# A change to a kernel

A Trainium2 kernel in raw Bass. Each change is traced through the code before it is run; then its result is given, and at the end why.

## The inputs

The reference program's inputs, by name, type and shape:

~~~text
x: float32 [2, 2048, 512]
cond_8: float32 [2, 8]
L0_cond_weight: float32 [8, 512, 512]
L0_cond_mask: float32 [512, 512]
L0_cond_bias: float32 [512]
L0_ffn_w_gate: float32 [2048, 512]
L0_ffn_w_up: float32 [2048, 512]
L0_ffn_w_down: float32 [512, 2048]
~~~

## The kernel

This version passes the check below. Parts that the changes do not touch are left out, as marked.

~~~python
from contextlib import ExitStack
import concourse.bass as bass
from concourse import mybir
F32 = mybir.dt.float32
BF16 = mybir.dt.bfloat16
F16 = mybir.dt.float16
ALU = mybir.AluOpType
ACT = mybir.ActivationFunctionType
AX = mybir.AxisListType
P = 128
BATCH, SEQ, HID, INNER, G = 2, 2048, 512, 2048, 8
TILES = BATCH * SEQ // P
HALF = TILES // BATCH
KH = HID // P
CH = INNER // 512
# ... lines 16 to 21 left out
XSLOTS = 8
LATE = TILES - 2
# ... lines 24 to 28 left out
PAIR_END = LATE // 2
COND_C = 6
SUM_BANK = (7, 7, 7)
ROUND = 12582912.0
QMAX = 127.0
FLOOR = 1e-5
GATE, UP, MIX = 4, 0, 6
GA, GB, LAST = (4, 6, 0), (5, 7, 3), (6, 7, UP)
DOWN, UDOWN = 2, 3
GFIRST = 3
GROUPS = HALF - GFIRST
GSTEP = 2 * GFIRST
USTEP = 10
UFIRST = (USTEP - GSTEP) // 2
# ... lines 43 to 45 left out
NB = HID // 2
def cond_bank(t):
    return t % 8 if t < PLAIN or t >= LATE else 2 * ((t // 2 - 7) % 3) + t % 2
def tiles_read(t):
    return t + 1 if t < PLAIN else PLAIN + t - LATE + 1
def apart(j):
    return isinstance(j, int) and (j < UDOWN or j == PAIRS - 1)
def down_places(j):
    if apart(j):
        return (DOWN, slice(0, HID // 2)), (DOWN + 1 if j < UDOWN else GB[0], slice(0, HID // 2))
    return (DOWN, slice(0, HID // 2)), (DOWN, slice(HID // 2, HID))
def pair_banks(r):
    return cond_bank(2 * r), cond_bank(2 * r + 1)
KB = KI // 2
QBUF = 4
LOOP = range(3, 7)
def build(nc, xT, x, y_col, wcond, mask, bias, w_gate, w_up, w_down, out):
    with ExitStack() as ctx:
        def sb(name, shape, dt):
            return ctx.enter_context(nc.sbuf_tensor(name, shape, dt))
        def sem(name):
            return ctx.enter_context(nc.semaphore(name))
        tern_gate = sb("tern_gate", [P, CH, KH, 512], F16)
        tern_up = sb("tern_up", [P, CH, KH, 512], F16)
        tern_down = sb("tern_down", [P, KI, HID], F16)
        mask_sb = tern_down[:, :, :].rearrange("p a n -> p (a n)").bitcast(F32).rearrange("p (b k n) -> p b k n", b=BATCH, k=KH)
        w_bot = sb("w_bot", [P, BATCH, KH, HID], F32)
        qT = sb("qT", [P, TILES, KH, P], F16)
        xT_sb = sb("xT_sb", [P, XSLOTS, KH, P], F32)
        wc = sb("wc", [P, KH, BLOCKS, HID], F32)
# ... lines 76 to 81 left out
        prod = area[:, 0:4096].rearrange("p (b n) -> p b n", b=2)
        qsum = area[:, 4096:6144].bitcast(F16).rearrange("p (i k n) -> p i k n", i=4, k=KB)
        q2 = area[:, 6144:7168].bitcast(F16)
# ... lines 85 to 95 left out
        ushared = post[:, 3584:4096]
# ... lines 97 to 101 left out
        bias_sb = sb("bias_sb", [P, HID], F32)
# ... lines 103 to 113 left out
        h_unit = sb("h_unit", [P, TILES], F32)
        gate_unit = sb("gate_unit", [P, TILES], F32)
        up_step = sb("up_step", [P, TILES], F32)
        out_unit = sb("out_unit", [P, TILES], F32)
        step_inv = sb("step_inv", [P, TILES], F32)
        p_floor = sb("p_floor", [P, TILES], F32)
# ... lines 120 to 122 left out
        p_scale = sb("p_scale", [P, 2], F32)
# ... lines 124 to 130 left out
        ps = ctx.enter_context(nc.psum_tensor("ps", [P, 8, 512], F32))
        s_small = sem("s_small")
        s_bias = sem("s_bias")
        s_mask = [[sem(f"s_mask{b}_{k}") for k in range(KH)] for b in range(BATCH)]
        s_wc = [[sem(f"s_wc{k}_{i}") for i in range(4)] for k in range(KH)]
# ... lines 136 to 138 left out
        s_q2T = [sem(f"s_q2T{i}") for i in range(2)]
# ... lines 140 to 180 left out
        prod_ready = sem("prod_ready")
        part_ready = sem("part_ready")
        p_col = sem("p_col")
# ... lines 184 to 186 left out
        even_rounded = sem("even_rounded")
# ... lines 188 to 190 left out
        up_half_psum = sem("up_half_psum")
# ... lines 192 to 197 left out
        gc22_done = [sem(f"gc22_done{q}") for q in range(3)]
        gsilu_ready = [sem(f"gsilu_ready{q}") for q in range(2)]
# ... lines 200 to 207 left out
        unit_done = sem("unit_done")
        s_xtail = sem("s_xtail")
        s_last = sem("s_last")
        q2_ready = [sem(f"q2_ready{i}") for i in range(2)]
        down_psum = sem("down_psum")
        result_ready = sem("result_ready")
# ... lines 214 to 220 stand in the diff
                   tern_down[:, :].rearrange("p (a k) n -> p a (k n)", a=PIECES).bitcast(BF16)]
        terns = [tern_gate[:, :].rearrange("p c k n -> p c (k n)"), tern_up[:, :].rearrange("p c k n -> p c (k n)"),
                 tern_down[:, :].rearrange("p (a k) n -> p a (k n)", a=PIECES)]
        def pair_shared(r):
            return shared0[:, r % 2] if 2 * r < HALF else cond_shared_sb[:, r % 2]
        block = ctx.enter_context(nc.Block())
        @block.sync
        def _(sp):
# ... lines 229 to 254 left out
            sp.dma_start(bias_sb[:, :], bias.partition_broadcast(P)).then_inc(s_bias, 16)
# ... lines 256 to 258 left out
            for k in range(KH):
# ... lines 260 to 269 left out
            sp.wait_ge(mix_psum, 2 * KH)
# ... lines 271 to 300 left out
            def transpose_q2(t):
                if t >= QBUF:
                    sp.wait_ge(down_psum, 7 * ((t - QBUF) // 2 + 1))
                for half in range(2):
                    sp.wait_ge(q2_ready[half], t + 1)
                    sp.dma_start_transpose(q2T[:, t % QBUF, KB * half:KB * half + KB, :],
                                           q2[:, 1024 * half:1024 * half + 1024]).then_inc(s_q2T[half], 16)
            def store(t):
                par = t % 2
                sp.wait_ge(result_ready, t + 1)
                sp.dma_start(out[t], result[:, par]).then_inc(s_store[par], 16)
# ... lines 312 to 324 stand in the diff
                    for q in range(QSLOTS):
                        sp.wait_ge(s_qT[q], 16 * (TILES // QSLOTS))
                    for i in range(2):
                        sp.dma_start(x_tail[:, i], x[LATE + i]).then_inc(s_xtail, 16)
            transpose_q2(TILES - 1)
            store(LATE - 2)
            sp.wait_ge(last_ready, 1)
            sp.dma_start(out[LATE], h_sb[:, 0]).then_inc(s_last, 16)
            for half in range(2):
                cut = slice(NB * half, NB * half + NB)
                sp.wait_ge(last_ready, 2 + half)
                sp.dma_start(out[LATE + 1][:, cut], h_sb[:, 1, cut]).then_inc(s_last, 16)
# ... lines 337 to 340 left out
        def _(pool):
# ... lines 342 to 346 left out
            def combine_gate(q):
                combos, done = gcombo[q], gcombo_ready[q]
                pool.wait_ge(tern_done, PIECES)
                pool.wait_ge(cond_psum, LATE - 2 if q == 0 else LATE)
# ... lines 351 to 359 left out
            def combine_cond(b):
# ... lines 361 to 363 left out
                pool.wait_ge((w_bot0_ready, w_bot1_ready)[b], KH)
# ... lines 365 to 370 left out
            def apply_mask(k):
                pool.wait_ge(half_merged, 2 * k + 2)
                pool.wait_ge(s_mask[1][k], 16)
                nc.gpsimd.tensor_tensor(w_bot[:, 1, k], w_bot[:, 1, k], mask_sb[:, 1, k], ALU.mult).then_inc(w_bot1_ready, 1)
            def scale_piece(m, a):
                pool.wait_ge(mean_step, 3 * (m + 1))
                nc.gpsimd.tensor_scalar(raws[m][:, a], raws[m][:, a], w_inv[:, m:m + 1], ROUND, ALU.mult, ALU.add
                                        ).then_inc(scaled, 1)
            def pair_sum(r, i):
# ... lines 380 to 389 left out
                in0, in1, op = ((a21, a22, ALU.add), (sums[:, 0], a11, ALU.subtract), (a11, a21, ALU.subtract),
# ... lines 391 to 399 left out
            for k in range(KH):
# ... lines 401 to 425 left out
            def unit_of(t):
                pool.wait_ge(p_col, 3 * t + 1)
                nc.gpsimd.tensor_scalar(out_unit[:, t:t + 1], p_max[:, t % 2:t % 2 + 1], up_step[:, t:t + 1], w_mean[:, 2:3],
                                        ALU.mult, ALU.mult).then_inc(unit_done, 1)
            def finish_first(j):
# ... lines 431 to 433 left out
                nc.gpsimd.tensor_tensor(result[:, 0], result[:, 0], x_res[:, 0], ALU.add).then_inc(result_ready, 1)
            def scale_c22(j):
                pool.wait_ge(c22_done, j + 1)
                nc.gpsimd.tensor_scalar(result[:, 1, NB:HID], result[:, 1, NB:HID], out_unit[:, 2 * j + 1:2 * j + 2], 1.0,
                                        ALU.mult, ALU.mult).then_inc(c22_scaled, 1)
            def finish_second(j):
# ... lines 440 to 442 left out
                nc.gpsimd.tensor_tensor(result[:, 1], result[:, 1], x_res[:, 1], ALU.add).then_inc(result_ready, 1)
            def add_tiles(g, i):
                t0, t1, b = GSTEP + 2 * g, GSTEP + 2 * g + 1, g % 2
                a11, a12, a21, a22 = qT[:, t0, 0:2], qT[:, t0, 2:4], qT[:, t1, 0:2], qT[:, t1, 2:4]
                if i == 0:
                    if g == 0:
                        pool.wait_ge(cond_psum, TILES)
                        for q in range(QSLOTS):
                            pool.wait_ge(s_qT[q], 16 * ((LATE - 1 - q) // QSLOTS + 1))
                    if g == GROUPS - 1:
                        for q in range(QSLOTS):
                            pool.wait_ge(s_qT[q], 16 * (TILES // QSLOTS))
# ... lines 455 to 461 left out
                in0, in1, op = ((a21, a22, ALU.add), (gsum[:, b, 0], a11, ALU.subtract), (a11, a21, ALU.subtract),
                                (a12, gsum[:, b, 1], ALU.subtract))[i]
                nc.gpsimd.tensor_tensor(gsum[:, b, i], in0, in1, op).then_inc(gsum_ready, 1)
            def combine_up(k):
                b11, b12, b21, b22 = tern_up[:, 0, k], tern_up[:, 2, k], tern_up[:, 0, 2 + k], tern_up[:, 2, 2 + k]
                if k == 0:
                    pool.wait_ge(prod_ready, 4 * GSTEP)
# ... lines 469 to 476 left out
                b0 = 2 * j % QBUF
                pool.wait_ge(sum_ready, 2 * j + 2)
                pool.wait_ge(down_psum, 7 * j - 2)
                nc.gpsimd.tensor_tensor(qsum[:, 3], q2T[:, b0, KB:KI], qsum[:, 1], ALU.subtract).then_inc(sum3_ready, 1)
            def second_sum(j):
# ... lines 482 to 508 stand in the diff
                        add_tiles((t - GSTEP + 2) // 2, 0)
                        add_tiles((t - GSTEP + 2) // 2, 1)
                    if t >= 4:
                        finish_first((t - 4) // 2)
                else:
# ... lines 514 to 519 left out
                        finish_second((t - 5) // 2)
                if t in (GSTEP, GSTEP + 1):
                    combine_up(t - GSTEP)
                unit_of(t)
                if t == 1:
                    combine_gate(1)
# ... lines 526 to 534 stand in the diff
                finish_second((t - 5) // 2)
                unit_of(t)
                second_sum((t - 3) // 2)
                if t + 1 < TILES - 2:
                    add_tiles((t - GSTEP + 3) // 2, 0)
                    add_tiles((t - GSTEP + 3) // 2, 1)
# ... lines 541 to 549 stand in the diff
            scale_c22(PAIRS - 1)
            finish_second(PAIRS - 1)
        @block.scalar
        def _(act):
            def abs_sum_piece(m, a):
                act.wait_ge(s_raw[m][a], 16)
                if m == 2 and a == 0:
                    act.wait_ge(w_bot1_ready, KH)
# ... lines 558 to 560 left out
            def cond_convert(t):
# ... lines 562 to 564 left out
                nc.scalar.activation(q_sb[:, q], h_sb[:, slot], ACT.Copy, bias=-ROUND).then_inc(q_ready, 1)
            def cond_round(t):
                slot = t % HSLOTS
                act.wait_ge(h_col, 3 * t + 3)
                nc.scalar.activation(h_sb[:, slot], h_sb[:, slot], ACT.Copy, bias=ROUND, scale=h_inv[:, slot:slot + 1]
# ... lines 570 to 572 left out
            def seed_bias(r):
# ... lines 574 to 578 left out
                nc.scalar.activation(ps[:, pair_banks(r)[1], 0:NB], bias_sb[:, 0:NB], ACT.Copy).then_inc(cond_seeded, 1)
            def copy_first(r):
# ... lines 581 to 584 left out
                nc.scalar.activation(ps[:, b0, 0:NB], ps[:, b1, 0:NB], ACT.Copy).then_inc(cond_copied, 1)
            def scale_down(a):
                act.wait_ge(mean_step, 9)
                nc.scalar.activation(raws[2][:, a], raws[2][:, a], ACT.Copy, bias=ROUND, scale=w_inv[:, 2:3]).then_inc(scaled_down, 1)
            def pair_round(r, i):
# ... lines 590 to 592 left out
                nc.scalar.activation(h_sb[:, t % HSLOTS], ps[:, pair_banks(r)[i]], ACT.Copy, bias=ROUND, scale=h_inv[:, c:c + 1]
# ... lines 594 to 600 left out
            def silu_chunk(s, i):
# ... lines 602 to 605 left out
                if n >= 2:
                    act.wait_ge(prod_ready, n - 1)
                bank = (GATE, GATE + 1)[i % 2] if s < GSTEP - 1 else GB[i % 2]
                nc.scalar.activation(silu[:, n % 2], ps[:, bank], ACT.Silu, scale=unit_column(s)).then_inc(silu_ready, 1)
            def copy_gshared(g, q):
                act.wait_ge(group_psum[q], 7 * g + 1)
                if g > 0:
                    act.wait_ge(gc22_done[q], g)
                nc.scalar.activation(gshared[:, q], ps[:, GA[q]], ACT.Copy).then_inc(gshared_copied[q], 1)
            def copy_ushared(n):
                act.wait_ge(group_psum[2], 7 * n + 1)
                if n > 0:
                    act.wait_ge(gc22_done[2], n)
# ... lines 619 to 625 stand in the diff
                if g == 0:
                    act.wait_ge(silu_ready, 4 * GSTEP)
                nc.scalar.activation(ps[:, GB[q]], ps[:, GA[q]], ACT.Copy).then_inc(gseed_copied[q], 1)
            def silu_block(g, q, i):
                s = GSTEP + 2 * g
                if s + i // 2 == HALF:
# ... lines 632 to 634 left out
                else:
                    act.wait_ge(gc22_done[q], g + 1)
                if g > 0 or i >= 2:
                    act.wait_ge(prod_ready, 4 * s + q + (-3, -1, 1, 3)[i])
                source = (ps[:, GB[q]], ps[:, GB[q]], ps[:, GA[q]], gc22[:, q])[i]
                nc.scalar.activation(gsilu[:, q, i % 2], source, ACT.Silu, scale=unit_column(s + i // 2)
                                     ).then_inc(gsilu_ready[q], 1)
            def round_tile(t, par):
# ... lines 643 to 652 stand in the diff
                else:
                    act.wait_ge(last_rounded, half + 1)
                if t > 0:
                    act.wait_ge(s_q2T[half], 16 * t)
                nc.scalar.activation(q2[:, 1024 * half:1024 * half + 1024], prod[:, par, 1024 * half:1024 * half + 1024],
                                     ACT.Copy, bias=-ROUND).then_inc(q2_ready[half], 1)
            def copy_shared(j):
# ... lines 660 to 662 left out
                bank, cut = down_places(j)[1]
                nc.scalar.activation(shared, ps[:, bank, cut], ACT.Copy).then_inc(shared_copied, 1)
            def copy_seed(j):
                act.wait_ge(down_psum, 7 * j + 2)
                act.wait_ge(shared_copied, j + 1)
                (abank, acut), (bank, cut) = down_places(j)
                nc.scalar.activation(ps[:, bank, cut], ps[:, abank, acut], ACT.Copy).then_inc(seed_copied, 1)
            def scale_c11(j):
# ... lines 671 to 674 left out
                bank, cut = down_places(j)[1]
                nc.scalar.activation(result[:, 0, 0:NB], ps[:, bank, cut], ACT.Copy, scale=out_unit[:, 2 * j:2 * j + 1]
                                     ).then_inc(c11_out, 1)
            def scale_c12(j):
# ... lines 679 to 682 left out
                bank, cut = down_places(j)[1]
                nc.scalar.activation(result[:, 0, NB:HID], ps[:, bank, cut], ACT.Copy, scale=out_unit[:, 2 * j:2 * j + 1]
                                     ).then_inc(c12_out, 1)
            def scale_c21(j):
# ... lines 687 to 690 left out
                nc.scalar.activation(result[:, 1, 0:NB], ps[:, DOWN, 0:NB], ACT.Copy, scale=out_unit[:, 2 * j + 1:2 * j + 2]
                                     ).then_inc(c21_out, 1)
            def odd_step(s):
                j = (s - 3) // 2 if s >= 3 else None
                g = (s - GSTEP) // 2 if s >= GSTEP else None
                nxt = (s + 1 - GSTEP) // 2 if GSTEP - 1 <= s < TILES - 1 else None
# ... lines 697 to 720 left out
                if s < GSTEP - 1:
                    convert(s - 1, 0, 0)
                    silu_chunk(s, 3)
                    convert(s - 1, 0, 1)
                    if j is not None:
                        copy_seed(j)
                else:
                    copy_seed(j)
                    convert(s - 1, 0, 0)
                if s == 1:
                    cond_round(LATE)
            def even_step(s):
# ... lines 733 to 744 left out
                if g is not None:
                    convert(s - 2, 0, 1)
# ... lines 747 to 754 left out
                if s > 0:
                    convert(s - 1, 1, 0)
                if j is not None:
                    scale_c12(j)
                if s > 0:
                    convert(s - 1, 1, 1)
                if g is None:
                    silu_chunk(s, 3)
                if s == 2:
                    cond_round(LATE + 1)
            def odd_half_step(s):
# ... lines 766 to 770 left out
                for q in range(2):
                    copy_gshared(nxt, q)
                copy_ushared(nxt - UFIRST)
                copy_shared(j)
                for q in range(2):
# ... lines 776 to 788 stand in the diff
                for q in range(2):
                    silu_block(g, q, 0)
                round_tile(s - 1, 1)
                scale_c11(j)
                for q in range(2):
                    silu_block(g, q, 1)
                convert(s - 1, 1, 0)
                convert(s - 1, 1, 1)
                scale_c12(j)
            for i in range(4):
                nc.scalar.dma_start(wc[:, 0, 2 * i:2 * i + 2], wcond[0, :, 2 * i:2 * i + 2]).then_inc(s_wc[0][i], 16)
            act.wait_ge(s_small, 16)
            nc.scalar.activation(warm[:, :], y_sb[:, 0:1], ACT.Silu)
            act.wait_ge(half_ready, 1)
            for k in range(KH):
                act.wait_ge(mix_psum, 2 * k + 1)
                for b in range(BATCH):
                    nc.scalar.activation(w_bot[:, b, k], ps[:, MIX], ACT.Copy, scale=half_on[:, b:b + 1]
# ... lines 807 to 845 left out
            for s in range(0, USTEP, 2):
                even_step(s)
                if s + 1 < USTEP - 1:
                    odd_step(s + 1)
            for s in range(USTEP - 1, TILES - 2, 2):
# ... lines 851 to 854 left out
            for half in range(2):
                convert(TILES - 1, 1, half)
            scale_c12(PAIRS - 1)
            scale_c21(PAIRS - 1)
            act.wait_ge(result_ready, LATE)
            nc.scalar.dma_start(out[LATE - 1], result[:, 1]).then_inc(s_store[1], 16)
        @block.vector
        def _(dve):
            def mix_weights():
                dve.wait_ge(ident_ready, 1)
                nc.vector.tensor_reduce(fold[:, :], ident[:, :].rearrange("p (g m) -> p m g", m=T16), AX.X, ALU.add
                                        ).then_inc(fold_ready, 1)
                nc.vector.tensor_reduce(half_on[:, :], ident[:, :].rearrange("p (c h m) -> p h c m", h=2, m=T16), AX.XY,
                                        ALU.add).then_inc(half_ready, 1)
                dve.wait_ge(s_small, 16)
                dve.wait_ge(fold_ready, 1)
                for i, b in enumerate((0, 1, 0)):
                    nc.vector.tensor_scalar(mix_w[:, T16 * i:T16 * i + T16], fold[:, :], y_sb[:, b:b + 1], None, ALU.mult
                                            ).then_inc(mix_w_ready, 1)
                dve.wait_ge(half_ready, 1)
            def merge_halves(k):
                for b in range(BATCH):
                    dve.wait_ge(mix_psum, 2 * k + 2)
                    dve.wait_ge(half_copied, 2 * k + b + 1)
                    nc.vector.scalar_tensor_tensor(out=w_bot[:, b, k], in0=ps[:, MIX + 1], scalar=half_on[:, 1 - b:2 - b],
                                                   in1=w_bot[:, b, k], op0=ALU.mult, op1=ALU.add).then_inc(half_merged, 1)
                    if b == 0:
                        apply_mask(k)
            def apply_mask(k):
                dve.wait_ge(half_merged, 2 * k + 1)
                dve.wait_ge(s_mask[0][k], 16)
                nc.vector.tensor_tensor(w_bot[:, 0, k], w_bot[:, 0, k], mask_sb[:, 0, k], ALU.mult).then_inc(w_bot0_ready, 1)
            def weight_mean(m):
                dve.wait_ge(abs_all_done, m + 1)
                nc.vector.tensor_reduce(w_mean[:, 3:4], ps[:, SUM_BANK[m], 0:PIECES], AX.X, ALU.add).then_inc(mean_step, 1)
                dve.wait_ge(mean_step, 3 * m + 1)
                nc.vector.tensor_scalar(w_mean[:, m:m + 1], w_mean[:, 3:4], 1.0 / (HID * INNER), FLOOR, ALU.mult, ALU.max
# ... lines 892 to 894 left out
            def ternary_piece(m, a):
# ... lines 896 to 900 left out
                nc.vector.tensor_scalar(terns[m][:, a], raws[m][:, a], -ROUND, 1.0, ALU.add, ALU.min).then_inc(clipped, 1)
                dve.wait_ge(clipped, n + 1)
                nc.vector.tensor_scalar(terns[m][:, a], terns[m][:, a], -1.0, None, ALU.max).then_inc(tern_done, 1)
            def cond_tile(t):
# ... lines 905 to 908 left out
                nc.vector.tensor_tensor(h_sb[:, slot], ps[:, cond_bank(t)], bias_sb[:, :], ALU.add).then_inc(h_ready, 1)
# ... lines 910 to 913 left out
                nc.vector.tensor_scalar(h_unit[:, t:t + 1], h_max[:, slot:slot + 1], FLOOR, 1.0 / QMAX, ALU.max, ALU.mult
# ... lines 915 to 917 left out
            def bias_difference():
                dve.wait_ge(s_bias, 16)
                nc.vector.tensor_tensor(bias_diff[:, :], bias_sb[:, NB:HID], bias_sb[:, 0:NB], ALU.subtract
                                        ).then_inc(bias_diff_ready, 1)
            def pair_share(r):
                dve.wait_ge(bias_diff_ready, 1)
                if r == PAIR0:
                    dve.wait_ge(w_bot1_ready, KH)
                dve.wait_ge(cond_shared, r - PAIR0 + 1)
                nc.vector.tensor_tensor(pair_shared(r), ps[:, COND_C, 0:NB], bias_diff[:, :], ALU.add
                                        ).then_inc(cond_shared_out, 1)
            def pair_seed(r):
# ... lines 930 to 932 left out
                nc.vector.tensor_tensor(ps[:, b0, NB:HID], ps[:, b1, 0:NB], pair_shared(r), ALU.add).then_inc(cond_summed, 1)
            def pair_c22(r):
# ... lines 935 to 937 left out
                nc.vector.tensor_tensor(ps[:, b1, NB:HID], ps[:, b1, 0:NB], pair_shared(r), ALU.add).then_inc(cond_c22, 1)
            def pair_largest(r):
# ... lines 940 to 946 left out
                for i in range(2):
                    nc.vector.tensor_scalar(h_unit[:, 2 * r + i:2 * r + i + 1], h_max[:, c + i:c + i + 1], FLOOR, 1.0 / QMAX,
                                            ALU.max, ALU.mult).then_inc(h_col, 1)
                dve.wait_ge(h_col, 6 * r + 4)
                nc.vector.reciprocal(h_inv[:, c:c + 2], h_unit[:, 2 * r:2 * r + 2]).then_inc(h_col, 2)
            def unit_step(half, i):
                cut = slice(HALF * half, HALF * half + HALF)
                if i == 0:
                    dve.wait_ge(mean_step, 6)
                    dve.wait_ge(h_col, 3 * HALF * (half + 1))
                    nc.vector.tensor_scalar(gate_unit[:, cut], h_unit[:, cut], w_mean[:, 0:1], None, ALU.mult
                                            ).then_inc(units_ready, 1)
                if i == 1:
                    nc.vector.tensor_scalar(up_step[:, cut], h_unit[:, cut], w_mean[:, 1:2], 1.0 / QMAX, ALU.mult, ALU.mult
                                            ).then_inc(units_ready, 1)
                if i == 2:
                    dve.wait_ge(units_ready, 4 * half + 2)
                    nc.vector.reciprocal(step_inv[:, cut], up_step[:, cut]).then_inc(units_ready, 1)
                if i == 3:
                    dve.wait_ge(units_ready, 4 * half + 3)
                    nc.vector.tensor_scalar(p_floor[:, cut], step_inv[:, cut], FLOOR / QMAX, None, ALU.mult
# ... lines 968 to 970 left out
            def add_blocks(j, i, b0, b1):
# ... lines 972 to 974 left out
                if i == 0:
                    for half in range(2):
                        dve.wait_ge(s_q2T[half], 32 * j + 32)
# ... lines 978 to 981 left out
                in0, in1, op = ((a21, a22, ALU.add), (qsum[:, 0], a11, ALU.subtract), (a11, a21, ALU.subtract),
# ... lines 983 to 985 left out
            def sum_seed(j):
# ... lines 987 to 989 left out
                bank, cut = down_places(j)[1]
                nc.vector.tensor_tensor(ps[:, bank, cut], ps[:, DOWN, 0:NB], shared, ALU.add).then_inc(seed_summed, 1)
            def sum_c22(j):
# ... lines 993 to 996 left out
                nc.vector.tensor_tensor(result[:, 1, NB:HID], ps[:, DOWN, 0:NB], shared, ALU.add).then_inc(c22_done, 1)
            def finish_last(i, c=None):
# ... lines 999 to 1002 left out
                dve.wait_ge(unit_done, TILES)
                nc.vector.scalar_tensor_tensor(out=h_sb[:, i, lo:hi], in0=ps[:, bank, 0:hi - lo], scalar=column(out_unit, LATE + i),
                                               in1=x_tail[:, i, lo:hi], op0=ALU.mult, op1=ALU.add).then_inc(last_ready, 1)
            def product(s, par, i, g=None, n=None):
# ... lines 1007 to 1009 left out
                else:
                    dve.wait_ge(gsilu_ready[i % 2], 4 * g + 2 * par + i // 2 + 1)
                    source = gsilu[:, i % 2, i // 2]
                up = ps[:, GB[2] if isinstance(s, int) and s == USTEP - 1 and i == 2 else UP + i % 2]
                if n is None:
                    dve.wait_ge(up_psum, 4 * s + i + 1)
                elif i % 2 == 1:
                    dve.wait_ge(up_half_psum, 2 * s + i // 2 + 1 - 2 * USTEP)
                    if isinstance(s, int) and s == TILES - 1 and i == 3:
# ... lines 1019 to 1025 stand in the diff
                if i % 2 == 0 and not (isinstance(s, int) and s < 2):
                    dve.wait_ge(q2_ready[i // 2], s - 1)
                nc.vector.tensor_tensor(prod[:, par, 512 * i:512 * i + 512], up, source, ALU.mult
                                        ).then_inc(prod_ready, 1)
            def sum_gseed(g, q):
                dve.wait_ge(group_psum[q], 7 * g + 4)
                dve.wait_ge(gshared_copied[q], g + 1)
                dve.wait_ge(gsilu_ready[q], 4 * g + 1)
                nc.vector.tensor_tensor(ps[:, GB[q]], ps[:, GA[q]], gshared[:, q], ALU.add).then_inc(gseed_summed[q], 1)
            def sum_gc22(g, q):
                first = isinstance(g, int) and g == 0
                dve.wait_ge(group_psum[q], 7 * g + 5)
                if not first:
                    dve.wait_ge(gsilu_ready[q], 4 * g)
                nc.vector.tensor_tensor(gc22[:, q], ps[:, GA[q]], gshared[:, q], ALU.add).then_inc(gc22_done[q], 1)
            def sum_useed(n):
                dve.wait_ge(group_psum[2], 7 * n + 4)
                dve.wait_ge(gshared_copied[2], n + 1)
                dve.wait_ge(prod_ready, 8 * n + 4 * USTEP + 1)
# ... lines 1045 to 1051 stand in the diff
                                        ).then_inc(part_ready, 2)
            def largest(s, par, i, lo, hi):
                dve.wait_ge(prod_ready, 4 * s + hi)
                nc.vector.tensor_reduce(p_part[:, par, i:i + 1], prod[:, par, 512 * lo:512 * hi], AX.X, ALU.max,
                                        apply_absolute_value=True).then_inc(part_ready, 1)
            def step(s, par, late=None, j=None, b0=0, g=None):
# ... lines 1058 to 1065 left out
                last = isinstance(s, int) and s == TILES - 1
# ... lines 1067 to 1072 left out
                if j is not None and par == 1:
                    add_blocks(j, 1, b0, b1)
                    if not (isinstance(s, int) and s == USTEP - 1):
# ... lines 1076 to 1093 left out
            def half_step(s, par, j, b0, g, n):
                last = isinstance(s, int) and s == TILES - 1
# ... lines 1096 to 1105 left out
                if last:
                    product(s, par, 2, g, n)
                if par == 1:
                    add_blocks(j, 1, b0, b0 + 1)
                else:
                    sum_seed(j)
# ... lines 1112 to 1120 stand in the diff
                if par == 0:
                    sum_c22(j)
                    largest(s, par, 1, 2, 4)
                elif last:
                    largest(s, par, 1, 3, 4)
                else:
                    largest_of_all(s, par)
                find_scale(s, par, last or par == 0)
            def find_scale(s, par, two=True):
# ... lines 1130 to 1132 left out
                nc.vector.tensor_scalar(p_max[:, par:par + 1], p_part[:, par, 0:1], p_part[:, par, 1:2] if two else column(p_floor, s),
                                        column(p_floor, s), ALU.max, ALU.max).then_inc(p_col, 1)
                dve.wait_ge(p_col, 3 * s + 1)
                nc.vector.reciprocal(p_inv[:, par:par + 1], p_max[:, par:par + 1]).then_inc(p_col, 1)
                dve.wait_ge(p_col, 3 * s + 2)
                nc.vector.tensor_scalar(p_scale[:, par:par + 1], p_inv[:, par:par + 1], QMAX, None, ALU.mult
                                        ).then_inc(p_col, 1)
            def round_last():
                dve.wait_ge(p_col, 3 * TILES)
                for half in range(2):
                    cut = prod[:, 1, 1024 * half:1024 * half + 1024]
                    nc.vector.tensor_scalar(cut, cut, p_scale[:, 1:2], ROUND, ALU.mult, ALU.add).then_inc(last_rounded, 1)
            mix_weights()
            for k in range(KH):
# ... lines 1147 to 1180 left out
            step(1, 1, LATE)
            step(2, 0, LATE + 1)
            step(3, 1, j=0, b0=0)
            for s in range(4, USTEP):
                step(s, s % 2, j=(s - 4 + s % 2) // 2, b0=(s - 4 + s % 2) % QBUF,
                     g=(s - GSTEP) // 2 if s >= GSTEP else None)
                if s < 8:
                    unit_step(1, s - 4)
                if s == 7:
# ... lines 1190 to 1196 stand in the diff
                half_step(4 * u + 3, 1, 2 * u, 0, 2 * u + 1 - GFIRST, 2 * u + 1 - USTEP // 2)
            for s in range(4 * LOOP[-1] + 4, TILES):
                half_step(s, s % 2, (s - 4 + s % 2) // 2, (s - 4 + s % 2) % QBUF, (s - GSTEP) // 2, (s - USTEP) // 2)
            round_last()
            add_blocks(PAIRS - 1, 3, (LATE - 2) % QBUF, (LATE - 1) % QBUF)
            sum_seed(PAIRS - 1)
            add_blocks(PAIRS - 1, 2, (LATE - 2) % QBUF, (LATE - 1) % QBUF)
# ... lines 1204 to 1208 left out
        def _(pe):
            def cond_products(t, ks):
                for k in ks:
                    ins = nc.tensor.matmul(ps[:, cond_bank(t)], xT_sb[:, t % XSLOTS, k], w_bot[:, t // HALF, k],
                                           start=(k == 0), stop=(k == KH - 1))
                    if k == KH - 1:
                        ins.then_inc(cond_psum, 1)
            def mix_products(k):
# ... lines 1217 to 1219 left out
                for half in range(2):
                    for c in range(4):
                        if half == 0:
                            pe.wait_ge(s_wc[k][c], 16)
                        ins = nc.tensor.matmul(ps[32 * c:32 * c + 32, MIX + half], mix_w[:, T16 * half:T16 * half + 32],
                                               wc[:, k, 2 * c + half], start=True, stop=True)
                    ins.then_inc(mix_psum, 1)
# ... lines 1227 to 1232 left out
            def tile_of(t, k):
                return qT[:, t, k] if isinstance(t, int) else qT[:, bass.ds(t, 1), k].rearrange("p a n -> p (a n)")
            def gate_chunk(s, i):
# ... lines 1236 to 1238 left out
                if s == GSTEP - 1:
                    bank = GB[i % 2]
                    if i == 0:
                        pe.wait_ge(silu_ready, 4 * s)
                    if i == 1:
                        pe.wait_ge(h_ready, tiles_read(TILES - 1))
                for k in range(KH):
                    ins = nc.tensor.matmul(ps[:, bank], tile_of(s, k), tern_gate[:, i, k], start=(k == 0), stop=(k == KH - 1))
                ins.then_inc(gate_psum, 1)
            def up_chunk(s, i):
                if not (isinstance(s, int) and s == 0 and i < 2):
                    pe.wait_ge(prod_ready, 4 * s + i - 1)
                bank = UP + i % 2
                if isinstance(s, int) and s == USTEP - 1 and i == 2:
                    bank = GB[2]
                    pe.wait_ge(c12_out, UDOWN)
                for k in range(KH):
                    ins = nc.tensor.matmul(ps[:, bank], tile_of(s, k), tern_up[:, i, k], start=(k == 0), stop=(k == KH - 1))
                ins.then_inc(up_psum, 1)
            def half_chunk(s, i):
                final = isinstance(s, int) and s == TILES - 1 and i == 3
                pe.wait_ge(prod_ready, 4 * s - 1 if final else 4 * s + i - 1)
                for k in range(KH):
                    ins = nc.tensor.matmul(ps[:, GB[2] if final else UP + 1], tile_of(s, k), tern_up[:, i, k], start=(k == 0), stop=(k == KH - 1))
                ins.then_inc(up_half_psum, 1)
            def chunk(s, i):
                gate_chunk(s, i)
                up_chunk(s, i)
            def group_product(g, q, i, t0, b):
                n = g if q < 2 else g - UFIRST
                first = isinstance(n, int) and n == 0
                if i == 0:
                    if q == 2:
                        if first:
                            pe.wait_ge(ucombo_ready, 8)
                        pe.wait_ge(prod_ready, 4 * t0 - 3)
                    elif first:
                        pe.wait_ge(gcombo_ready[q], 8)
                        pe.wait_ge(h_ready, tiles_read(TILES - 1))
                        pe.wait_ge(silu_ready, 4 * GSTEP - 4)
                    else:
                        pe.wait_ge(gsilu_ready[q], 4 * g - 1)
# ... lines 1281 to 1286 left out
                if i == 6:
                    pe.wait_ge(gc22_done[q], n + 1)
                if i in (0, 3, 4, 5):
                    pe.wait_ge(gsum_ready, 4 * g + (1, 0, 0, 2, 4, 3)[i])
                bank = (GA, GA, GB, GA, GA, GB, GA)[i][q]
                for k in range(2):
                    if i in (1, 2, 6):
                        tile = tile_of(t0 + (1 if i == 6 else 0), k + (0 if i == 1 else 2))
# ... lines 1295 to 1299 left out
                    else:
                        weight = (ucombo[0][:, k], tern_up[:, 0, k], tern_up[:, 0, 2 + k], ucombo[1][:, k], ucombo[2][:, k],
                                  tern_up[:, 2, 2 + k], ucombo[3][:, k])[i]
                    ins = nc.tensor.matmul(ps[:, bank], tile, weight, start=(i < 2 and k == 0), stop=(k == 1),
                                           skip_group_check=(i >= 2))
                ins.then_inc(group_psum[q], 1)
            def down_product(j, i, b0, b1):
# ... lines 1307 to 1313 left out
                if i == 0 and isinstance(j, int) and j == PAIRS - 1:
                    pe.wait_ge(gsilu_ready[0], 4 * GROUPS - 2)
# ... lines 1316 to 1325 left out
                if i in (1, 2):
                    pe.wait_ge(s_q2T[i - 1], 32 * j + 16)
                if i == 6:
                    pe.wait_ge(s_q2T[1], 32 * j + 32)
# ... lines 1330 to 1335 left out
                bank, cut = down_places(j)[(1, 0, 1, 0, 1, 0, 0)[i]]
                for k in range(KB):
# ... lines 1338 to 1341 left out
                    ins = nc.tensor.matmul(ps[:, bank, cut], tile, weight, start=(i < (2 if apart(j) else 1) and k == 0), stop=(k == KB - 1),
                                           skip_group_check=(i >= (2 if apart(j) else 1)))
                ins.then_inc(down_psum, 1)
            def down_plain(t, half):
                pe.wait_ge(s_q2T[half], 16 * t + 16)
                for k in range(KB * half, KB * half + KB):
                    ins = nc.tensor.matmul(ps[:, LAST[0]], q2T[:, t % QBUF, k], tern_down[:, k], start=(k == 0),
                                           stop=(k == KI - 1))
                if half == 1:
                    ins.then_inc(plain_psum, 1)
            def down_cut(t, half, c):
                pe.wait_ge(s_q2T[half], 16 * t + 16)
                if half == 0 and c == 0:
                    pe.wait_ge(prod_ready, 4 * TILES)
                for k in range(KB * half, KB * half + KB):
                    ins = nc.tensor.matmul(ps[:, LAST[1 + c], 0:NB], q2T[:, t % QBUF, k],
                                           tern_down[:, k, NB * c:NB * c + NB], start=(k == 0), stop=(k == KI - 1))
                if half == 1:
                    ins.then_inc(plain_psum, 1)
# ... lines 1361 to 1363 left out
            for k in range(1, KH):
# ... lines 1365 to 1367 left out
            early_products(KH - 1, range(FIRST, EARLY))
# ... lines 1369 to 1377 left out
            def pair_product(r, i):
# ... lines 1379 to 1404 left out
                for k in range(2):
# ... lines 1406 to 1409 left out
                    ins = nc.tensor.matmul(place, tile, weight, start=(i == 0 and k == 0), stop=(k == 1),
                                           skip_group_check=(i > 0))
                if i == 0:
                    ins.then_inc(cond_shared, 1)
                if i == 1:
                    ins.then_inc(cond_first, 1)
                if i == 3:
                    ins.then_inc(cond_u2, 1)
                if i == 4:
                    ins.then_inc(cond_u3, 1)
                if i == 6:
                    ins.then_inc(cond_psum, 2)
            for t in range(EARLY, SEEDED):
                pe.wait_ge(s_xT[t % XSLOTS], 16 * (t // XSLOTS + 1))
                if t == MIX:
                    pe.wait_ge(half_copied, 2 * KH)
                if t == MIX + 1:
                    pe.wait_ge(half_merged, 2 * KH)
                cond_products(t, range(KH))
            for r in range(PAIR0, PAIR_END):
                if r == HALF // 2:
                    pe.wait_ge(w_bot1_ready, KH)
# ... lines 1432 to 1446 left out
            for s in range(3):
                if s < 2:
                    pe.wait_ge(s_qT[s], 16)
                else:
                    for q in range(QSLOTS):
                        pe.wait_ge(s_qT[q], 16 * ((LATE - 1 - q) // QSLOTS + 1))
                if s == 0:
                    pe.wait_ge(tern_done, PIECES)
                    pe.wait_ge(h_rounded, LATE - 4)
# ... lines 1456 to 1460 left out
                    pe.wait_ge(h_rounded, LATE - 2)
                for c in range(CH):
# ... lines 1463 to 1467 left out
                    if (s, c) in LATE_SLICES:
                        i, k = LATE_SLICES[s, c]
                        t = LATE + i
# ... lines 1471 to 1475 left out
            pe.wait_ge(h_rounded, LATE)
            def step(s, odd, j, b0, g, gb):
                first = isinstance(j, int) and j == 0
                for i in range(CH):
# ... lines 1480 to 1491 left out
                    if odd:
# ... lines 1493 to 1496 left out
                        if i >= 1 and g is not None:
                            for q in range(3 if isinstance(s, int) and s == USTEP - 1 else 2):
# ... lines 1499 to 1534 left out
                    for q in range(3):
                        group_product(g + 1, q, 2, s + 1, 1 - gb)
            step(3, 1, 0, 0, None, 0)
            for s in range(4, USTEP):
                g = (s - GSTEP) // 2
                step(s, s % 2, (s - 4 + s % 2) // 2, (s - 4 + s % 2) % QBUF, g if s >= GSTEP - 1 else None, g % 2)
# ... lines 1541 to 1547 stand in the diff
                odd_half_step(4 * u + 3, 2 * u, 0, 2 * u + 1 - GFIRST, 1 - GFIRST % 2)
            for q in range(QSLOTS):
                pe.wait_ge(s_qT[q], 16 * (TILES // QSLOTS))
            for s in range(4 * LOOP[-1] + 4, TILES):
                g = (s - GSTEP) // 2
                (even_half_step, odd_half_step)[s % 2](s, (s - 4 + s % 2) // 2, (s - 4 + s % 2) % QBUF,
                                                       g if s < TILES - 1 else None, g % 2)
            b0 = (LATE - 2) % QBUF
            down_product(PAIRS - 1, 2, b0, b0 + 1)
            down_product(PAIRS - 1, 3, b0, b0 + 1)
            for half in range(2):
                down_plain(LATE, half)
            down_product(PAIRS - 1, 4, b0, b0 + 1)
            down_product(PAIRS - 1, 5, b0, b0 + 1)
            for c in range(2):
                down_cut(LATE + 1, 0, c)
            down_product(PAIRS - 1, 6, b0, b0 + 1)
            for c in range(2):
                down_cut(LATE + 1, 1, c)
def kernel(x, cond_8, L0_cond_weight, L0_cond_mask, L0_cond_bias, L0_ffn_w_gate, L0_ffn_w_up, L0_ffn_w_down):
# ... lines 1568 to 1573 left out
    tiles = x.reshape(TILES, P, HID)
    swap = np.arange(P) ^ T16
    xT = tiles.reshape(TILES, P, KH, P).transpose(0, 3, 2, 1)
    xT = np.concatenate([xT[:HALF], xT[HALF:][:, swap]])
    mask = np.asarray(L0_cond_mask).reshape(HID, KH, P).transpose(2, 1, 0)
    arrays = {
# ... lines 1580 to 1582 left out
        "wcond": a(np.asarray(L0_cond_weight).reshape(G, HID, KH, BLOCKS, T16).transpose(2, 0, 4, 3, 1).reshape(KH, P, BLOCKS, HID)),
        "mask": a(np.stack([mask, mask[swap]])),
        "bias": a(np.asarray(L0_cond_bias)),
        "w_gate": a(np.asarray(L0_ffn_w_gate).reshape(CH, 512, KH, P).transpose(0, 3, 2, 1).reshape(PIECES, P, 2048)),
        "w_up": a(np.asarray(L0_ffn_w_up).reshape(CH, 512, KH, P).transpose(0, 3, 2, 1).reshape(PIECES, P, 2048)),
# ... lines 1588 to 1591 left out
    out = nc.dram_tensor("out", (TILES, P, HID), F32, kind="ExternalOutput").ap()
# ... lines 1593 to 1595 left out
~~~

## The check

Each version is built for the chip and then run in the instruction-level simulator with its race detector on. The run must end, and the outputs must be finite and agree with the reference within bounds. A version can fail by a data race, a semaphore race, a deadlock, NaN or inf, wrong values, a read of memory that it has not written, or a refusal by the build. The simulator fills memory that was never written with NaN and refuses most reads of bytes that still belong to an earlier tile. The race detector takes semaphore waits and drains, with what follows from them, as order. Queue order serves between TensorE's matmuls and transposes, except in the row-tile case below; on another engine it does not order a compute instruction's write after an earlier compute instruction's read, whatever the distance. It also counts as data races, when nothing orders them, two engines on one PSUM bank and 32-partition quadrant, reads included; two matmuls from different row tiles of one tiling mode into one bank and quadrant; and two Pool instructions in which different Q7 cores both read or both write the same 16 partitions, the cores being counted from each operand's start partition. A wait on an engine's compute instruction covers its earlier compute instructions. Most reads of SBUF or PSUM bytes last written under another tensor's name are refused, padding included.

## Change 1, to the kernel above

~~~diff
--- before.py
+++ after.py
@@ -214,7 +214,6 @@
         plain_psum = sem("plain_psum")
         last_ready = sem("last_ready")
         last_rounded = sem("last_rounded")
-        tail_rounded = sem("tail_rounded")
         raws = [raw_a, raw_b, raw_a]
         abs_out = [tern_gate[:, :].rearrange("p c k n -> p c (k n)").bitcast(BF16),
                    tern_up[:, :].rearrange("p c k n -> p c (k n)").bitcast(BF16),
@@ -312,13 +311,13 @@
                 if t + 2 < LATE:
                     sp.dma_start(x_res[:, par], x[t + 2]).then_inc(s_xres[par], 16)
             for s in range(1, TILES):
+                if s % 2 == 0 or s < 5 or s >= USTEP - 1:
+                    transpose_q2(s - 1)
                 if s % 2 == 1 and s >= 5:
                     store(s - 5)
-                    if s == TILES - 1:
+                    store(s - 4)
+                    if s < USTEP - 1:
                         transpose_q2(s - 1)
-                    store(s - 4)
-                if s < TILES - 1:
-                    transpose_q2(s - 1)
                 if s in (2, 3):
                     transpose_q(LATE + s - 2)
                 if s == 4:
@@ -482,27 +481,14 @@
                 b0 = 2 * j % QBUF
                 pool.wait_ge(down_psum, 7 * j - 1)
                 nc.gpsimd.tensor_tensor(qsum[:, 2], q2T[:, b0, 0:KB], q2T[:, b0 + 1, 0:KB], ALU.subtract).then_inc(sum2_ready, 1)
-            def round_even(t):
+            def round_even(t, half):
                 pool.wait_ge(p_col, 3 * t + 3)
-                nc.gpsimd.tensor_scalar(prod[:, 0], prod[:, 0], p_scale[:, 0:1], ROUND, ALU.mult, ALU.add).then_inc(even_rounded, 1)
+                cut = prod[:, 0, 1024 * half:1024 * half + 1024]
+                nc.gpsimd.tensor_scalar(cut, cut, p_scale[:, 0:1], ROUND, ALU.mult, ALU.add).then_inc(even_rounded, 1)
             def convert_even(t):
-                pool.wait_ge(even_rounded, (t - USTEP) // 2 + 2)
-                for half in range(2):
-                    cut = slice(1024 * half, 1024 * half + 1024)
-                    pool.wait_ge(s_q2T[half], 16 * t)
-                    nc.gpsimd.tensor_scalar(q2[:, cut], prod[:, 0, cut], -ROUND, 1.0, ALU.add, ALU.mult).then_inc(q2_ready[half], 1)
-            def round_first_half(t):
-                pool.wait_ge(p_col, 3 * t + 3)
-                cut = prod[:, 0, 0:1024]
-                nc.gpsimd.tensor_scalar(cut, cut, p_scale[:, 0:1], ROUND, ALU.mult, ALU.add).then_inc(even_rounded, 1)
-            def convert_half(t, half):
-                if half == 0:
-                    pool.wait_ge(even_rounded, (t - USTEP) // 2 + 2)
-                else:
-                    pool.wait_ge(tail_rounded, 1)
-                pool.wait_ge(s_q2T[half], 16 * t)
-                cut = slice(1024 * half, 1024 * half + 1024)
-                nc.gpsimd.tensor_scalar(q2[:, cut], prod[:, 0, cut], -ROUND, 1.0, ALU.add, ALU.mult).then_inc(q2_ready[half], 1)
+                pool.wait_ge(even_rounded, t - USTEP + 4)
+                pool.wait_ge(s_q2T[1], 16 * t)
+                nc.gpsimd.tensor_scalar(q2[:, 1024:2048], prod[:, 0, 1024:2048], -ROUND, 1.0, ALU.add, ALU.mult).then_inc(q2_ready[1], 1)
             for t in range(USTEP - 1):
                 if t % 2 == 0:
                     if GSTEP - 2 <= t:
@@ -526,9 +512,10 @@
                 if t == 2:
                     combine_gate(0)
             for t in range(USTEP - 1, TILES - 1, 2):
-                round_even(t - 1)
+                round_even(t - 1, 0)
+                round_even(t - 1, 1)
+                convert_even(t - 1)
                 scale_c22((t - 5) // 2)
-                convert_even(t - 1)
                 add_tiles((t - GSTEP + 1) // 2, 3)
                 add_tiles((t - GSTEP + 1) // 2, 2)
                 third_sum((t - 3) // 2)
@@ -541,9 +528,9 @@
                 finish_first((t - 3) // 2)
                 unit_of(t + 1)
             scale_c22(PAIRS - 2)
-            round_first_half(LATE)
-            for half in range(2):
-                convert_half(LATE, half)
+            round_even(LATE, 0)
+            round_even(LATE, 1)
+            convert_even(LATE)
             finish_second(PAIRS - 2)
             unit_of(TILES - 1)
             finish_first(PAIRS - 1)
@@ -619,7 +606,7 @@
                 nc.scalar.activation(ushared, ps[:, GA[2]], ACT.Copy).then_inc(gshared_copied[2], 1)
             def copy_useed(n):
                 act.wait_ge(group_psum[2], 7 * n + 2)
-                act.wait_ge(prod_ready, 4 * (USTEP - 1) + 3 if n == 0 else 4 * (USTEP + 2 * n - 2) + 3)
+                act.wait_ge(prod_ready, 4 * (USTEP + 2 * n - 1) + 3)
                 nc.scalar.activation(ps[:, GB[2]], ps[:, GA[2]], ACT.Copy).then_inc(gseed_copied[2], 1)
             def copy_gseed(g, q):
                 act.wait_ge(group_psum[q], 7 * g + 2)
@@ -643,10 +630,10 @@
                 act.wait_ge(p_col, 3 * t + 3)
                 nc.scalar.activation(prod[:, par], prod[:, par], ACT.Copy, bias=ROUND, scale=p_scale[:, par:par + 1]
                                      ).then_inc(p_rounded, 1)
-            def round_half(t, half):
-                act.wait_ge(p_col, 3 * t + 3)
-                cut = prod[:, t % 2, 1024 * half:1024 * half + 1024]
-                nc.scalar.activation(cut, cut, ACT.Copy, bias=ROUND, scale=p_scale[:, t % 2:t % 2 + 1]).then_inc(tail_rounded, 1)
+            def convert_even(t):
+                act.wait_ge(even_rounded, t - USTEP + 3)
+                act.wait_ge(s_q2T[0], 16 * t)
+                nc.scalar.activation(q2[:, 0:1024], prod[:, 0, 0:1024], ACT.Copy, bias=-ROUND).then_inc(q2_ready[0], 1)
             def convert(t, par, half):
                 if t < TILES - 1:
                     act.wait_ge(p_rounded, t + 1 if t < USTEP - 2 else USTEP - 2 + (t - USTEP + 3) // 2)
@@ -776,13 +763,14 @@
                     copy_gseed(nxt, q)
                 copy_useed(nxt - UFIRST)
                 copy_seed(j)
+                convert_even(s - 1)
             def last_step():
                 for i in (2, 3):
                     for q in range(2):
                         silu_block(GROUPS - 1, q, i)
                 scale_c21(PAIRS - 2)
-                round_half(LATE, 1)
                 copy_shared(PAIRS - 1)
+                convert_even(LATE)
                 copy_seed(PAIRS - 1)
             def even_half_step(s):
                 j, g = (s - 4) // 2, (s - GSTEP) // 2
@@ -1019,7 +1007,7 @@
                         up = ps[:, GB[2]]
                 elif i == 2 and par == 1:
                     dve.wait_ge(gc22_done[2], n + 1)
-                    up = bias_sb[:, :]
+                    up = ps[:, GB[2]]
                 else:
                     dve.wait_ge(group_psum[2], 7 * n + (3, 7, 6)[i + par])
                     up = ps[:, (GB, GA)[par][2]]
@@ -1045,7 +1033,8 @@
                 nc.vector.tensor_tensor(ps[:, GB[2]], ps[:, GA[2]], ushared, ALU.add).then_inc(gseed_summed[2], 1)
             def sum_uc22(n):
                 dve.wait_ge(group_psum[2], 7 * n + 5)
-                nc.vector.tensor_tensor(bias_sb[:, :], ps[:, GA[2]], ushared, ALU.add).then_inc(gc22_done[2], 1)
+                dve.wait_ge(prod_ready, 8 * n + 4 * USTEP + 3)
+                nc.vector.tensor_tensor(ps[:, GB[2]], ps[:, GA[2]], ushared, ALU.add).then_inc(gc22_done[2], 1)
             def largest_of_all(s, par):
                 dve.wait_ge(prod_ready, 4 * s + 4)
                 nc.vector.tensor_reduce(p_part[:, par, 0:1], prod[:, par], AX.X, ALU.max, apply_absolute_value=True
@@ -1112,9 +1101,10 @@
                     for q in range(2):
                         sum_gc22(g, q)
                     largest(s, par, 0, 0, 2)
-                    sum_uc22(n)
                 if not last:
                     product(s, par, 2, g, n)
+                if par == 0:
+                    sum_uc22(n)
                 if last:
                     largest(s, par, 0, 0, 3)
                 product(s, par, 3, g, n)
@@ -1190,7 +1180,7 @@
                     dve.wait_ge(units_ready, 8)
             for s in range(USTEP, 4 * LOOP[0]):
                 half_step(s, s % 2, (s - 4 + s % 2) // 2, (s - 4 + s % 2) % QBUF, (s - GSTEP) // 2, (s - USTEP) // 2)
-            with dve.Fori(LOOP[0], LOOP[-1] + 1, 1) as u:
+            for u in LOOP:
                 half_step(4 * u, 0, 2 * u - 2, 0, 2 * u - GFIRST, 2 * u - USTEP // 2)
                 half_step(4 * u + 1, 1, 2 * u - 1, 2, 2 * u - GFIRST, 2 * u - USTEP // 2)
                 half_step(4 * u + 2, 0, 2 * u - 1, 2, 2 * u + 1 - GFIRST, 2 * u + 1 - USTEP // 2)
@@ -1541,7 +1531,7 @@
             for s in range(USTEP, 4 * LOOP[0]):
                 g = (s - GSTEP) // 2
                 (even_half_step, odd_half_step)[s % 2](s, (s - 4 + s % 2) // 2, (s - 4 + s % 2) % QBUF, g, g % 2)
-            with pe.Fori(LOOP[0], LOOP[-1] + 1, 1) as u:
+            for u in LOOP:
                 even_half_step(4 * u, 2 * u - 2, 0, 2 * u - GFIRST, GFIRST % 2)
                 odd_half_step(4 * u + 1, 2 * u - 1, 2, 2 * u - GFIRST, GFIRST % 2)
                 even_half_step(4 * u + 2, 2 * u - 1, 2, 2 * u + 1 - GFIRST, 1 - GFIRST % 2)
~~~

### Trace

1. Hunks in order.
 - `tail_rounded` is dropped.
 - SP: `transpose_q2` and `store` are reordered for odd `s`.
 - Pool: `round_even` is split by half (two `even_rounded` increments per tile), `convert_even` keeps only half 1 of `q2`, and the tail helpers go. The Pool loop and tail call the new forms.
 - ACT `copy_useed`: `prod_ready` threshold.
 - ACT: `round_half` is replaced by `convert_even` for half 0, called in `odd_half_step` and `last_step`.
 - DVE `product`: the C22 source for an odd tile with `i == 2` moves from `bias_sb` to `ps[:, GB[2]]`, which is bank 3.
 - DVE `sum_uc22`: it writes bank 3 with a new `prod_ready` wait, and is moved after `product(s, 0, 2)`.
 - DVE and PE: `Fori` becomes a Python loop over `LOOP` = 3..6.

2. Constants. TILES = 32, LATE = 30, HALF = 16, GFIRST = 3, GSTEP = 6, USTEP = 10, UFIRST = 2, GROUPS = 13. The last `n` is (30-10)/2 = 10. PAIRS is set in a left-out line; `for t ... TILES - 2` and `finish_second(PAIRS - 1)` fit 15.

3. Do the `even_rounded` counts agree? Pool starts at t = 9 with tile 8: counts 1 and 2. ACT waits `t - USTEP + 3` = 1, Pool waits `t - USTEP + 4` = 2. Tile 10 gives 3 and 4, and the waits are 3 and 4. Tiles 8..28 make 11 tiles and 22 increments; LATE gives 23 and 24, against waits of 23 and 24. The counts close. Every increment comes from Pool, in its own order. `tail_rounded` has no remaining printed user.

4. Are the bytes of `prod[:, 0]` and `q2` ordered? ACT reads `prod[:, 0, 0:1024]` after the first rounding, while Pool rounds other bytes, 1024:2048. Both converters wait `s_q2T[half] >= 16 * t`, so the transpose of tile t-1 has left `q2`. The next product into `prod[:, 0]` is for tile t+2, and it waits `q2_ready[i // 2], s - 1` = t+1, which is met once tile t is converted. `q2_ready[0]` now comes from ACT alone and `q2_ready[1]` from Pool for even tiles and ACT for odd ones. ACT's conversion of t+1 waits `s_q2T[half] >= 16 * (t + 1)`, which follows the transpose of t, itself after `q2_ready[half] >= t + 1`. This chain closes. The ACT operation with a constant bias, SBUF to SBUF, has the same form as `convert`.

5. Does the SP order deadlock? At s = 9 SP runs `transpose_q2(8)`, waiting `down_psum` 21 (pairs 0..2), then `store(4)` and `store(5)`. Pair 2 needs result slots freed by `store(2)` and `store(3)`, which ran at s = 7. At s = 31 `transpose_q2(30)` waits 7 * 14 = 98. Pair 13 (tiles 26 and 27) needs stores 24 and 25, issued at s = 29. At each s every tile is transposed once: even s always, odd s below 5 or from 9 first, s = 5 and 7 after the stores, and tile 31 after the loop. No cycle is found.

6. Can ACT's new waits block? `copy_useed(n)` waits `4 * (USTEP + 2n - 1) + 3`: n = 0 gives 39, product 2 of tile 9; n = 1 gives 47, product 2 of tile 11. In `odd_half_step` at s = 9 that product needs silu values and PE chunks issued earlier, plus `q2_ready[1] >= 8`, from the previous even step. `convert_even(s - 1)` follows it and needs only Pool, which waits `p_col`. No printed line makes product 2 of tile s wait for an ACT instruction after `copy_useed`. It closes.

7. Bank 3 in a steady group, n = 0, tiles 10 and 11. C12 is finished by `group_psum[2] >= 6` and read by `product(10, 0, 2)`, raising `prod_ready` to 43. `sum_uc22(0)` waits 8 * 0 + 40 + 3 = 43, so the write follows that read, then raises `gc22_done[2]` to 1. `product(11, 1, 2)` waits `gc22_done[2] >= n + 1` and reads bank 3, raising `prod_ready` to 47. The next writer is `copy_useed(1)`, waiting 47. PE's i = 2 for bank 3 accumulates onto that seed. The seed copy is thus properly delayed: the new lifetime of bank 3 ends at product 2 of the odd tile. VectorE may write fp32 to PSUM, and the instruction has one PSUM input (bank 0), within the Trainium skill's PSUM rule.

8. Does any other writer of bank 3 rely on the old, shorter lifetime? `half_chunk` does:
 `final = isinstance(s, int) and s == TILES - 1 and i == 3`
 `pe.wait_ge(prod_ready, 4 * s - 1 if final else 4 * s + i - 1)`
 with output `ps[:, GB[2] if final else UP + 1]`. For s = 31 the wait is 123 = 4 * 30 + 3, product 2 of tile 30. Under the old code C12 was the last thing in bank 3 and 123 covered its read. This line is not in the diff.

9. Now in bank 3 for n = 10: `sum_uc22(10)` waits 80 + 40 + 3 = 123 and writes C22 there. `product(31, 1, 2)` reads it and raises `prod_ready` to 127. PE's final chunk waits only for 123, the very count that also admits the C22 write, and overwrites bank 3 with `start=(k == 0)`.

10. Could other PE waits put the final chunk later? `half_chunk(31, 1)`, if issued before it, waits 124, `product(30, 0, 3)`, which follows `sum_uc22(10)` on DVE. That could order the write, but not the read at 127. The non-final form would wait 126, also short of 127. `down_product(PAIRS - 1, 0)` waits `gsilu_ready[0] >= 4 * GROUPS - 2` = 50, a silu of tile 30. Its other waits and the body of `odd_half_step` on PE are left out. In DVE's last `half_step`, product 2 runs just before `add_blocks(j, 1, ...)`; PE's later i = 2..6 of that pair stand after the step loop, so they follow the final chunk. No printed wait ahead of the final chunk reaches 127.

11. Could DVE be held so that the read always precedes? `product(31, 1, 3)` waits for the final chunk through `up_half_psum`, but `product(31, 1, 2)` waits only `gc22_done[2] >= 11`, a q2 count and a silu. Nothing orders PE's write of bank 3 after that read. The Trainium skill says a TensorE write and a VectorE access of one bank and quadrant at once is a collision, whatever the address. Besides the conflict, the columns of C22 can be replaced by the final up chunk.

12. Unrolled loops: `isinstance` branches now see ints, but u = 3..6 gives s = 12..27 and pairs 4..12, so `apart(j)` stays false and s == 31 never matches. Thresholds evaluate to the same numbers. These close.

13. Ranking: the one fault found is the unaltered wait of 123 on the final `half_chunk` into bank 3, which now also holds C22 until count 127. It shows up as two unordered accesses at tile 31. Wrong values would be a consequence, reported after the race detector. The left-out PE lines leave a small chance of an ordering. The forecast is a data race.

Verdict before the run: it fails with a data race (chance of passing: 10 in 100).

### Result

The version failed with a data race.

~~~text
PsumBankConflict: PSUM bank conflict (core 0): DVE READ(ps) and the earlier PE WRITE(ps) both use PSUM bank 3, partitions 0-31, and nothing orders them: the earlier instruction is PE instruction #1963 and engine DVE is only synchronized with PE instructions through #1951.
Prior Instruction I-6954 :  PE Matmult out=[dt.float32@ps_set+1536:[[4096, 128], [1, 512]]] in=[dt.float16@tern_up_set+7680:[[8192, 128], [1, 512]], dt.float16@qT_set+16256:[[16384, 128], [1, 128]]] start_tensor_calc=False stop_tensor_calc=True tile_size=(128, 128) tile_position=(0, 0)  update:S[up_half_psum]++1
Current Instruction I-4092 : DVE TensorTensor wait:S[q2_ready1]>=30 out=[dt.float32@wc_set+11264:[[16384, 128], [1, 512]]] in=[dt.float32@ps_set+1536:[[4096, 128], [1, 512]], dt.float32@xT_sb_set+2560:[[4096, 128], [1, 512]]] op=AluOpType.mult  update:S[prod_ready]++1
~~~

## Trying a fix

Steps 8 to 11 found it: PE #1963, of `half_chunk(31, 3)`, writes bank 3 unordered with DVE's `product(31, 1, 2)`, the read carrying `q2_ready1>=30`. A repair must raise the wait from 123 to that read's count, 127; moving C22 back would undo the change.

~~~diff
--- before.py
+++ after.py
@@ -1248,5 +1248,5 @@
             def half_chunk(s, i):
                 final = isinstance(s, int) and s == TILES - 1 and i == 3
-                pe.wait_ge(prod_ready, 4 * s - 1 if final else 4 * s + i - 1)
+                pe.wait_ge(prod_ready, 4 * s + i if final else 4 * s + i - 1)
                 for k in range(KH):
                     ins = nc.tensor.matmul(ps[:, GB[2] if final else UP + 1], tile_of(s, k), tern_up[:, i, k], start=(k == 0), stop=(k == KH - 1))
~~~

At tile 31 the final chunk now waits 124 + 3 = 127, after product 2 reads C22 and before product 3, which needs the chunk. A deadlock is the new risk, but the message shows DVE's read resting on PE only through #1951, and the final chunk's four matmuls end at #1963. What stays open is the tail after tile 31, where the first fault could hide another. Chance of passing: 87 in 100.

The patched version passed the check.

The run confirms that waiting for 127 puts the final chunk after the C22 read and that no deadlock follows; the patched version was not run on a chip. The patch cures the fault with no more order than bank 3 needs. It gives up the overlap of that chunk, and of PE work queued behind it, with product 2 of tile 31. "Would undo the change" is too wide: returning C22 to `bias_sb` would undo only that part. "Must" is too strong too: sending the final chunk to `UP + 1` under the non-final wait, with `product` reading it there, would also keep it off C22.

## Why change 1 failed

The check counts two engines on one PSUM bank and quadrant as a race unless something orders them, and a `prod_ready` wait covers only reads up to its count. The starting kernel used the same wait safely, because its last read of bank 3 before the final chunk was at 123 and C22 lay in SBUF.

A chip could return wrong values too. The Trainium skill's PSUM page says hardware does not arbitrate a bank collision, and a chunk that lands between the C22 write and its read overwrites C22, since it has `start=(k == 0)`.

The trace in hindsight. Steps 8 to 11 decided it, and they hold.

Step 6 is false at "needs only Pool": `convert_even` on ACT also has `act.wait_ge(s_q2T[0], 16 * t)`, which SP's transposes meet; for t = 8 that is 128. Step 4's `q2_ready[1]` "from Pool for even tiles" holds only from tile 8 on: for the even tiles before it, ACT's `convert` makes that increment.

Steps 10 and 13 rested partly on left-out PE lines. The message settles that doubt: nothing orders the PE write against the read. The deadlock question of step 5 is settled by the patched version, which keeps the new SP order and ran to its end.

To carry over. When a result moves into a PSUM bank and lengthens that bank's use, recheck that every later write to the bank, and every other engine's access to the same quadrants of it, is ordered against the new accesses, including a special case for the last tile that the diff leaves alone.
